# A change to a kernel

A Trainium2 kernel in raw Bass. Each change is traced through the code before it is run; then its result is given, and at the end why.

## The inputs

From the reference program:

~~~python
kernel_name = 'mk_macaron_d2_jaxref_r8_6a3c23'
~~~

The reference program's inputs, by name, type and shape:

~~~text
L0_attn_hidden_states: float32 [1, 1024, 512]
L0_attn_Wq: float32 [512, 4096]
L0_attn_bq: float32 [4096]
L0_attn_Wk: float32 [512, 4096]
L0_attn_bk: float32 [4096]
L0_attn_Wv: float32 [512, 4096]
L0_attn_bv: float32 [4096]
L0_attn_Wo: float32 [4096, 512]
L0_attn_bo: float32 [512]
L0_attn_gq: float32 [4096]
L0_attn_gk: float32 [4096]
L0_ffn_w12: float32 [1024, 512]
L0_ffn_b12: float32 [1024]
L0_ffn_w3: float32 [512, 512]
L0_ffn_b3: float32 [512]
L1_attn_Wq: float32 [4096, 512]
L1_attn_bq: float32 [4096]
L1_attn_Wk: float32 [1024, 512]
L1_attn_bk: float32 [1024]
L1_attn_Wv: float32 [1024, 512]
L1_attn_bv: float32 [1024]
L1_attn_Wo: float32 [512, 4096]
L1_attn_M: float32 [8, 128, 128]
L1_attn_z: float32 [8, 128]
L1_ffn_w_gate: float32 [1376, 512]
L1_ffn_w_up: float32 [1376, 512]
L1_ffn_w_down: float32 [512, 1376]
~~~

## The kernel

This version passes the check below. Parts that the changes do not touch are left out, as marked.

~~~python
from contextlib import ExitStack
import concourse.bass as bass
from concourse import mybir
F32 = mybir.dt.float32
F32R = mybir.dt.float32r
ALU = mybir.AluOpType
ACT = mybir.ActivationFunctionType
AX = mybir.AxisListType
P = 128
TOK = 1024
DM = 512
NT = TOK // P
KB = DM // P
HALF = 512
# ... lines 15 to 21 left out
HEADS = 32
HD = 128
INNER = HEADS * HD
GROUP = HALF // HD
NGROUPS = HEADS // GROUP
M0 = 512
MB0 = M0 // P
INTER = 1376
IB = (INTER + P - 1) // P
QSCALE = 128.0
ROUND = float(2 ** 23)
# ... lines 33 to 40 left out
def wait(eng, sem, value):
    if isinstance(value, int) and value <= 0:
        return
    eng.wait_ge(sem, value)
class Core:
# ... lines 46 to 53 left out
        self.ln = LayerNormBuffers(nc, ctx)
# ... lines 55 to 58 left out
    def open_attention(self, ctx):
# ... lines 60 to 66 left out
        cols = ctx.enter_context(nc.sbuf_tensor("cols", [P, whole(4 * HEADS + NT + 3 * GROUP)], F32))
        self.cols = {n: cols[:, i * HEADS:(i + 1) * HEADS] for i, n in enumerate(("bq", "bk", "gq", "gk"))}
# ... lines 69 to 95 left out
    def bank(self, b):
        return self.ps[b // 2][:, (b % 2) * HALF:(b % 2 + 1) * HALF]
# ... lines 98 to 108 left out
class Prefetch:
# ... lines 110 to 136 left out
    def low(self, eng, engine):
        eng.wait_ge(self.s_hi, 1)
        engine.tensor_tensor(self.first.lo[:, :self.n], self.first.raw[:, :self.n],
                                     self.first.hi[:, :self.n], ALU.subtract).then_inc(self.s_lo, 1)
# ... lines 141 to 162 left out
class LayerNormBuffers:
    def __init__(self, nc, ctx):
        def sb(name, shape, dt=F32):
            return ctx.enter_context(nc.sbuf_tensor(f"ln_{name}", shape, dt))
# ... lines 167 to 175 left out
class LayerNorm:
    STEPS = NT + 3
    def __init__(self, core, ctx, tag, banks, prefetch, ahead, ahead_at=NT, keep=None, sign=1.0):
        self.ahead_at, self.keep, self.sign = ahead_at, keep, sign
        self.prefetch, self.first_products = prefetch, ahead(core)
        self.core, self.nc, self.banks, b = core, core.nc, banks, core.ln
        self.stats, self.meanvar, self.var, self.sd, self.r0, self.corr, self.rstd, self.xn, self.hi, self.lo = (
            b.stats, b.meanvar, b.var, b.sd, b.r0, b.corr, b.rstd, b.xn, b.hi, b.lo)
        def sem(name):
            return core.semaphore(f"{tag}_ln_{name}")
# ... lines 186 to 205 left out
    def normalise(self, v, k):
        nc = self.nc
        t = k - 2
        if 0 <= t < NT:
            v.wait_ge(self.s_rstd, t + 1)
            wait(v, self.s_T, t - 1)
            nc.vector.tensor_scalar(self.xn[:, t % 2, :], self.core.x[:, t, :], self.meanvar[:, t, 0:1],
                                    self.rstd[:, t:t + 1], ALU.subtract, ALU.mult).then_inc(self.s_xn, 1)
# ... lines 214 to 216 left out
    def low(self, v, t):
        v.wait_ge(self.s_hi, t + 1)
        self.nc.vector.tensor_tensor(self.lo[:, :, t * P:(t + 1) * P], self._psum(t),
                                     self.hi[:, :, t * P:(t + 1) * P], ALU.subtract).then_inc(self.s_lo, 1)
# ... lines 221 to 229 left out
    def newton(self, pool, k):
        nc = self.nc
        t = k - 1
        if 0 <= t < NT:
            c = slice(t, t + 1)
            pool.wait_ge(self.s_r0, t + 1)
            nc.gpsimd.tensor_tensor(self.corr[:, c], self.var[:, c], self.r0[:, c], ALU.mult).then_inc(self.s_corr, 1)
# ... lines 237 to 304 left out
def product(nc, out, pairs, start=True, stop=True, more=False):
    terms = []
    for (sh, sl), (mh, ml) in pairs:
        terms.append((sh, mh))
        if ml is not None:
            terms.append((sh, ml))
        if sl is not None:
            terms.append((sl, mh))
    for n, (s, m) in enumerate(terms):
        last = nc.tensor.matmul(out, s, m, start=(start and n == 0), stop=(stop and n == len(terms) - 1),
                                skip_group_check=more)
    return last
def setup_block(core, ins, following, ahead):
    nc, ln = core.nc, core.ln
    SIZE = NT // NH
    with ExitStack() as ctx:
# ... lines 321 to 348 left out
        def _(v):
# ... lines 350 to 354 left out
            def variances(i):
                c = batch(i)
                v.wait_ge(s_aggr, SIZE * (i + 1))
                nc.vector.tensor_scalar(ln.var[:, c], ln.meanvar[:, c, 1], LN_EPS, None, ALU.add).then_inc(s_var, 1)
            def roots(i):
# ... lines 360 to 363 left out
                nc.vector.tensor_tensor(ln.corr[:, c], ln.var[:, c], ln.r0[:, c], ALU.mult).then_inc(s_corr, 1)
                v.wait_ge(s_corr, 2 * i + 1)
                nc.vector.scalar_tensor_tensor(out=ln.corr[:, c], in0=ln.corr[:, c], scalar=-0.5, in1=ln.r0[:, c],
                                               op0=ALU.mult, op1=ALU.mult).then_inc(s_corr, 1)
                v.wait_ge(s_corr, 2 * i + 2)
                nc.vector.scalar_tensor_tensor(out=ln.rstd[:, c], in0=ln.corr[:, c], scalar=1.5, in1=ln.r0[:, c],
                                               op0=ALU.add, op1=ALU.mult).then_inc(s_rstd, 1)
            def normalise(t):
                v.wait_ge(s_rstd, t // SIZE + 1)
                wait(v, s_T, t - 1)
                nc.vector.tensor_scalar(ln.xn[:, t % 2, :], core.x[:, t, :], ln.meanvar[:, t, 0:1],
                                        ln.rstd[:, t:t + 1], ALU.subtract, ALU.mult).then_inc(s_xn, 1)
            def low(t):
                v.wait_ge(s_hi, t + 1)
                nc.vector.tensor_tensor(ln.lo[:, :, t * P:(t + 1) * P], psum(t), ln.hi[:, :, t * P:(t + 1) * P],
                                        ALU.subtract).then_inc(s_lo, 1)
# ... lines 380 to 440 left out
def ffn0_block(core, ins, tag, following, ahead, weights=None):
    nc = core.nc
    x, xT = core.x, core.ln
    with ExitStack() as ctx:
        def sb(name, shape, dt=F32):
            return ctx.enter_context(nc.sbuf_tensor(f"{tag}_{name}", shape, dt))
        def sem(name):
            return core.semaphore(f"{tag}_{name}")
        prefetch = ValuePrefetch(core, tag, weights, following[0]) if weights else Prefetch(core, ctx, tag, following)
        ln = LayerNorm(core, ctx, tag, (6, 7), prefetch, ahead, keep=weights.xT if weights else None)
# ... lines 451 to 465 left out
        biased, down_done, added, left_in = sem("biased"), sem("down_done"), sem("added"), sem("left_in")
# ... lines 467 to 471 left out
        def _(sp):
# ... lines 473 to 482 left out
            if weights:
                for n in core.cols:
                    sp.dma_start(core.cols[n], ins[n]).then_inc(core.cols_in, 16)
# ... lines 486 to 493 left out
        def _(pool):
            pool.wait_ge(b3_in, 16)
            nc.gpsimd.tensor_tensor(b3[:], b3[:], core.half.broadcast_to([P, DM]), ALU.mult).then_inc(biased, 1)
            pool.wait_ge(biased, 1)
            for u, (mb, th) in enumerate(units):
                nc.gpsimd.tensor_tensor(x[:, u, :], x[:, u, :], b3[:], ALU.add).then_inc(biased, 1)
# ... lines 500 to 509 left out
        def _(v):
            for u, (mb, th) in enumerate(units):
                x1, x2 = core.bank(2 * (u % 2)), core.bank(2 * (u % 2) + 1)
                if th == 0 and mb + 1 < MB0:
                    v.wait_ge(w_hi_done, mb + 1)
                    nxt = w[(mb + 1) % 2]
                    nc.vector.tensor_tensor(nxt.lo[:], nxt.raw[:], nxt.hi[:], ALU.subtract).then_inc(w_lo_done, 1)
# ... lines 517 to 529 left out
            for k in range(ln.STEPS):
                ln.vector_first(v, k)
                if k < NT:
                    v.wait_ge(down_done, k + 1)
                    v.wait_ge(biased, k + 2)
                    nc.vector.scalar_tensor_tensor(out=x[:, k, :], in0=core.bank(4 + k % 2), scalar=0.5,
                                                   in1=x[:, k, :], op0=ALU.mult, op1=ALU.add).then_inc(added, 1)
                    v.wait_ge(added, k + 1)
# ... lines 538 to 569 left out
        def _(pe):
# ... lines 571 to 578 left out
            def down(k, blocks):
                s = slice(k * P, (k + 1) * P)
                return product(nc, core.bank(4 + k % 2), [
                    ((h_hi[:, m, s], h_lo[:, m, s]), (w3_hi[:, m, :], w3_lo[:, m, :])) for m in blocks],
                    start=blocks[0] == 0, stop=blocks[-1] == MB0 - 1)
# ... lines 584 to 588 left out
            for k in range(ln.STEPS):
                if k < NT:
                    pe.wait_ge(h_lo_done, NH * (MB0 - 1) + k * P // HALF + 1)
                    wait(pe, added, k - 1)
                    down(k, range(MB0 - 1 if k < 2 else 0, MB0)).then_inc(down_done, 1)
                ln.tensor(pe, k)
def qkv_block(core, ins, scratch, values):
    nc = core.nc
    with ExitStack() as ctx:
        def sb(name, shape, dt=F32):
            return ctx.enter_context(nc.sbuf_tensor(f"qkv_{name}", shape, dt))
        def sem(name):
            return core.semaphore(f"qkv_{name}")
        QUADS, UNITS, EARLY, WITHIN, BODY = 4, 8, 5, 1, 6
# ... lines 603 to 607 left out
        LAST = NGROUPS * QUADS
# ... lines 609 to 645 left out
        stored, q_stored = ([sem(f"{n}{i}") for i in range(4)] for n in ("stored", "q_stored"))
# ... lines 647 to 677 left out
        def res_free(eng, g, j, kind):
            wait(eng, sq_done, square(g, j - 1, kind) + 1 if j else square(g - 1, QUADS - 1, kind) + 1)
            if is_query(j):
                wait(eng, stored[kind], nth(g, j) * 16)
# ... lines 682 to 697 left out
        def _(sp):
# ... lines 699 to 702 left out
            def store(g, j, kind):
# ... lines 704 to 712 left out
                else:
                    dst = there("k")
                    sp.wait_ge(c_done[kind], g * QUADS + j + 1)
                    sp.dma_start(dst, res[kind][:]).then_inc(stored[kind], 16)
# ... lines 717 to 725 left out
            def body(g):
# ... lines 727 to 754 left out
                if is_last(g):
                    for kind in range(4):
                        sp.wait_ge(stored[kind], 16)
                        sp.wait_ge(q_stored[kind], 32)
                    sp.wait_ge(p3_done, LAST)
# ... lines 760 to 765 left out
            for i in range(4):
                sp.wait_ge(stored[i], NGROUPS * 2 * 16)
# ... lines 768 to 772 left out
        def _(pool):
            def sums_of_weights(g, j, fourth):
# ... lines 775 to 777 left out
                if fourth:
                    wait(pool, late_lo, c)
                    pool.wait_ge(s_made, c * 4 + 3)
                    nc.gpsimd.tensor_tensor(s[3], a12, s[1], ALU.subtract).then_inc(s_made, 1)
# ... lines 782 to 784 left out
                nc.gpsimd.tensor_tensor(s[0], a21, a22, ALU.add).then_inc(s_made, 1)
                nc.gpsimd.tensor_tensor(s[2], a11, a21, ALU.subtract).then_inc(s_made, 1)
                pool.wait_ge(s_made, c * 4 + 1)
                nc.gpsimd.tensor_tensor(s[1], s[0], a11, ALU.subtract).then_inc(s_made, 1)
            def add_square(g, j, kind):
# ... lines 790 to 793 left out
                nc.gpsimd.tensor_tensor(part, part, sq[square(0, j, kind) % 4], ALU.add).then_inc(acc_done, 1)
            def add_output_bias(t):
                pool.wait_ge(bo_in, 16)
                nc.gpsimd.tensor_tensor(core.x[:, t, :], core.x[:, t, :], bo, ALU.add).then_inc(bo_added, 1)
# ... lines 798 to 828 left out
        def _(act):
# ... lines 830 to 848 left out
            def shared(g, j, kind):
                n, m = nth(g, j), square(g, j, kind)
                act.wait_ge(c_done[kind], g * QUADS + j + 1)
                if is_query(j):
                    wait(act, q_stored[kind], n * 32)
                    nc.scalar.activation(q_hi[kind][:], res[kind][:], ACT.Copy,
                                         scale=gain_now[:, head(j, kind):head(j, kind) + 1]).then_inc(q_hi_done, 1)
# ... lines 856 to 933 left out
            for t in range(AHEAD):
                c = slice(t, t + 1)
                act.wait_ge(bias_done, t + 1)
                nc.scalar.activation(core.acc[:, t, :], core.ps[t][:], ACT.Exp, bias=core.nbias[:, c],
                                     scale=core.rq[:, c], accum_out=core.sums[:, c])
        @block.vector
        def _(v):
# ... lines 941 to 964 left out
            def evict(g, j, kind, bank, kept):
                res_free(v, g, j, kind)
                nc.vector.tensor_tensor(res[kind][:], bank, kept, ALU.add).then_inc(c_done[kind], 1)
# ... lines 968 to 982 left out
            def keep_u2(g, j):
# ... lines 984 to 986 left out
                nc.vector.tensor_scalar(u2[j % 2], e_bank(j), bias_now[j % 2][:, head(j, C12):head(j, C12) + 1], None,
                                        ALU.add).then_inc(u2_kept, 1)
# ... lines 989 to 992 left out
            def evict_values(g, u):
# ... lines 994 to 997 left out
                nc.vector.tensor_tensor(v_res[u % 2][:], values_bank(g, u), bv[:], ALU.add).then_inc(v_res_done, 1)
            def factors():
                v.wait_ge(sums_done, 1)
                nc.vector.tensor_scalar(ms, SUMS_BANK[:, 0:2 * NT].rearrange("p (a t) -> p a t", a=2),
                                        1.0 / INNER, RMS_EPS, ALU.mult, ALU.add).then_inc(ms_done, 1)
# ... lines 1003 to 1005 left out
                nc.vector.tensor_tensor(corr, ms, r0, ALU.mult).then_inc(rs_done, 1)
                v.wait_ge(rs_done, 2)
                nc.vector.tensor_tensor(corr, corr, r0, ALU.mult).then_inc(rs_done, 1)
                v.wait_ge(rs_done, 3)
                nc.vector.tensor_scalar(corr, corr, -0.5, 1.5, ALU.mult, ALU.add).then_inc(rs_done, 1)
                v.wait_ge(rs_done, 4)
                nc.vector.tensor_tensor(rs, r0, corr, ALU.mult).then_inc(rs_done, 1)
                v.wait_ge(rs_done, 5)
                nc.vector.tensor_scalar(core.rq, rs[:, 0, :], float(HD) ** -0.5, None,
                                        ALU.mult).then_inc(rms_done, 1)
# ... lines 1016 to 1018 left out
            def first_key():
# ... lines 1020 to 1024 left out
                nc.vector.tensor_tensor(core.kn, core.k_raw, core.rk[:], ALU.mult).then_inc(kn_done, 1)
# ... lines 1026 to 1028 left out
            def first_maxima():
                for t in range(AHEAD):
# ... lines 1031 to 1034 left out
                    nc.vector.tensor_scalar(core.nbias[:, c], core.maxes[:, c], core.rq[:, c], -1.0,
                                            ALU.mult, ALU.mult).then_inc(bias_done, 1)
            f = [[of_raw(k, h) for h in range(NH)] for k in (0, 2)]
            def low_right(k, h, n):
                b = (slice(None), slice(k, k + 2), slice(h * HALF, (h + 1) * HALF))
                v.wait_ge(t_hi_done, n)
                nc.vector.tensor_tensor(t_lo[b], of_raw(k, h), t_hi[b], ALU.subtract).then_inc(t_lo_done, 1)
            nc.vector.tensor_tensor(f[0][0], f[0][1], f[0][0], ALU.subtract).then_inc(t_made, 1)
            v.wait_ge(core.cols_in, 16 * len(core.cols))
            nc.vector.tensor_tensor(gain, gain, core.cols["gk"], ALU.mult).then_inc(gain_done, 1)
            v.wait_ge(t_made, 1)
            nc.vector.tensor_tensor(f[0][1], f[1][1], f[0][1], ALU.subtract).then_inc(t_made, 1)
# ... lines 1047 to 1050 left out
            nc.vector.tensor_tensor(f[1][1], f[1][1], f[0][0], ALU.subtract).then_inc(t_made, 1)
# ... lines 1052 to 1056 left out
            def body(g):
                for j in range(QUADS):
# ... lines 1059 to 1068 left out
                    if j == 0 and is_first(g):
                        v.wait_ge(t_made, 3)
                        nc.vector.tensor_tensor(f[1][0], f[1][0], f[1][1], ALU.subtract).then_inc(t_made, 1)
# ... lines 1072 to 1116 left out
        def _(pe):
# ... lines 1118 to 1151 left out
            def sums():
                pe.wait_ge(acc_done, 2 + LAST * 4)
# ... lines 1154 to 1220 left out
def attention_block(core, ins, scratch, following, ahead):
# ... lines 1222 to 1227 left out
    with ExitStack() as ctx:
        def sb(name, shape, dt=F32):
            return ctx.enter_context(nc.sbuf_tensor(f"at_{name}", shape, dt))
        def sem(name):
            return core.semaphore(f"at_{name}")
# ... lines 1233 to 1255 left out
        s_wo, s_added = sem("wo_done"), sem("added")
        prefetch = Prefetch(core, ctx, "at", following)
        ln = LayerNorm(core, ctx, "at", (2, 3), prefetch, ahead)
# ... lines 1259 to 1315 left out
        def _(pool):
            def part_lo(dst, a, b, done, count, arrived):
                pool.wait_ge(arrived, count)
                nc.gpsimd.tensor_tensor(dst, a, b, ALU.subtract).then_inc(done, 1)
            def k_norm(h):
                pool.wait_ge(k_in, h * 16)
                wait(pool, k_hi, h - 1)
                nc.gpsimd.tensor_tensor(kn[:], k_raw[:], rk, ALU.mult).then_inc(kn_done, 1)
# ... lines 1324 to 1348 left out
        def _(act):
# ... lines 1350 to 1357 left out
            def step(i, l):
                p = BODY * i + l
                if l % 4 == OUT_LAG % 4 and exists(i, l, OUT_LAG):
# ... lines 1361 to 1363 left out
                    nc.scalar.activation(y2[jp][0][:], core.bank(PV_BANK), ACT.Copy).then_inc(s_y_hi, 1)
# ... lines 1365 to 1375 left out
                if exists(i, l) and not made_ahead(i, l):
                    act.wait_ge(s_bias, p + 1)
                    wait(act, s_T, 2 * (p - 4) + 2)
                    nc.scalar.activation(probs[l % 4], scores(l)[:], ACT.Exp, bias=nbias[:, l % 4:l % 4 + 1],
                                         scale=rq[:, l % NT:l % NT + 1], accum_out=sums[:, l % 4:l % 4 + 1])\
# ... lines 1381 to 1402 left out
        def _(v):
            def step(i, l):
                p = BODY * i + l
                if l % 4 == OUT_LAG % 4 and exists(i, l, OUT_LAG):
                    J, jp, _, _ = lagging(i, l, OUT_LAG)
                    v.wait_ge(s_y_hi, J + 1)
                    nc.vector.tensor_tensor(y2[jp][1][:], core.bank(PV_BANK), y2[jp][0][:], ALU.subtract)\
                        .then_inc(s_y_lo, 1)
                if exists(i, l) and not made_ahead(i, l):
# ... lines 1412 to 1414 left out
                    nc.vector.tensor_scalar(nbias[:, l % 4:l % 4 + 1], maxes[:, l % 4:l % 4 + 1],
                                            rq[:, l % NT:l % NT + 1], -1.0, ALU.mult, ALU.mult)\
                        .then_inc(s_bias, count(i, l))
                if exists(i, l, T_LAG):
                    q = p - T_LAG
                    _, jp, _, w = lagging(i, l, T_LAG)
                    for b in range(2):
                        v.wait_ge(s_pT_hi, 2 * q + b + 1)
                        out = (slice(None), slice(4 * b, 4 * b + 4), slice(w * P, (w + 1) * P))
                        nc.vector.tensor_tensor(
                            pT2[jp][1][out], T_BANKS[:, b * HALF:(b + 1) * HALF].rearrange("p (k n) -> p k n", k=4),
                            pT2[jp][0][out], ALU.subtract).then_inc(s_pT_lo, 1)
# ... lines 1427 to 1430 left out
                if exists(i, l, WO_LAG):
# ... lines 1432 to 1438 left out
                    nc.vector.scalar_tensor_tensor(out=x[:, tile, :], in0=core.bank(WO_BANK), scalar=rsums[:, c:c + 1],
                                                   in1=x[:, tile, :], op0=ALU.mult, op1=ALU.add)\
# ... lines 1441 to 1449 left out
        def _(pe):
            def step(i, l):
                p = BODY * i + l
                if exists(i, l) and not made_ahead(i, l):
# ... lines 1454 to 1464 left out
                    s = slice(qt * P, (qt + 1) * P)
                    for n in range(NH):
                        m = slice(n * HALF, (n + 1) * HALF)
                        last = product(nc, scores(l)[:, m], [((qh[:, s], ql[:, s]), (kh[:, m], kl[:, m]))])
# ... lines 1469 to 1479 left out
                if exists(i, l, WO_LAG):
# ... lines 1481 to 1486 left out
                    s = slice(w * P, (w + 1) * P)
                    product(nc, core.bank(WO_BANK), [((y2[jp][0][:, s], y2[jp][1][:, s]),
                                                      (o2[hp][0][:], o2[hp][1][:]))]).then_inc(s_wo, 1)
                if exists(i, l, PV_LAG):
# ... lines 1491 to 1500 left out
                    for n, (a, b, k) in enumerate(terms):
                        last = nc.tensor.matmul(core.bank(PV_BANK), a[:, k, :], b[:, k, :], start=(c == 0 and n == 0),
# ... lines 1503 to 1511 left out
class Truncation:
    def __init__(self, core, ctx, tag):
        self.nc = nc = core.nc
        def sb(name):
            return ctx.enter_context(nc.sbuf_tensor(f"{tag}_{name}", [P, 2, HALF], F32))
        def sem(name):
            return core.semaphore(f"{tag}_{name}")
        self.clipped, self.mag, self.sign, self.near, self.over = (
            sb(n) for n in ("clipped", "magnitude", "sign", "nearest", "over"))
        self.s_clip, self.s_mag, self.s_sign, self.s_near, self.s_over, self.s_floor, self.s_out = (
            sem(n) for n in ("clip_done", "magnitude_done", "sign_done", "nearest_done", "over_done", "floor_done",
                             "trunc_done"))
    def clip(self, v, n):
        s = n % 2
        self.nc.vector.tensor_scalar(self.clipped[:, s, :], self.clipped[:, s, :], -QSCALE, QSCALE - 1,
                                     ALU.max, ALU.min).then_inc(self.s_clip, 1)
    def magnitude(self, act, n, scale=1.0):
        s = n % 2
        act.wait_ge(self.s_clip, n + 1)
        wait(act, self.s_out, n - 1)
        self.nc.scalar.activation(self.mag[:, s, :], self.clipped[:, s, :], ACT.Abs, scale=scale)\
            .then_inc(self.s_mag, 1)
        self.nc.scalar.activation(self.sign[:, s, :], self.clipped[:, s, :], ACT.Sign).then_inc(self.s_sign, 1)
    def nearest(self, v, n):
        s = n % 2
        v.wait_ge(self.s_mag, n + 1)
        wait(v, self.s_out, n - 1)
        self.nc.vector.tensor_scalar(self.near[:, s, :], self.mag[:, s, :], ROUND, ROUND, ALU.add, ALU.subtract)\
            .then_inc(self.s_near, 1)
        v.wait_ge(self.s_near, n + 1)
        self.nc.vector.tensor_tensor(self.over[:, s, :], self.near[:, s, :], self.mag[:, s, :], ALU.is_gt)\
            .then_inc(self.s_over, 1)
    def lower(self, engine, eng, n):
        s = n % 2
        eng.wait_ge(self.s_over, n + 1)
        engine.tensor_tensor(self.near[:, s, :], self.near[:, s, :], self.over[:, s, :], ALU.subtract)\
            .then_inc(self.s_floor, 1)
    def signed(self, engine, eng, n, out):
        s = n % 2
        eng.wait_ge(self.s_floor, n + 1)
        eng.wait_ge(self.s_sign, n + 1)
        engine.tensor_tensor(out, self.near[:, s, :], self.sign[:, s, :], ALU.mult).then_inc(self.s_out, 1)
def ffn1_block(core, ins, tag, following=None, ahead=None, out=None):
    nc = core.nc
    x, xT = core.x, core.ln
    with ExitStack() as ctx:
        def sb(name, shape, dt=F32):
            return ctx.enter_context(nc.sbuf_tensor(f"{tag}_{name}", shape, dt))
        def sem(name):
            return core.semaphore(f"{tag}_{name}")
        prefetch = Prefetch(core, ctx, tag, following) if out is None else None
        ln = LayerNorm(core, ctx, tag, (4, 5, 2, 3), prefetch, ahead, sign=-1.0) if out is None else None
        tr = Truncation(core, ctx, tag)
        w = [core.first, Chunk(nc, ctx, f"{tag}_w", raw=core.second_raw)]
        wd = [sb(f"wd{i}", [P, DM]) for i in range(2)]
        wd_hi, wd_lo = sb("wd_hi", [P, IB, DM], F32R), sb("wd_lo", [P, IB, DM], F32R)
        sig = sb("sig", [P, 2, HALF])
        silu = sb("silu", [P, 2, HALF])
        inter = sb("inter", [P, IB, TOK], F32R)
        q8 = sb("q8", [P, 2, HALF])
        w_in = [sem(f"w_in{i}") for i in range(2)]
        wd_in = [sem(f"wd_in{i}") for i in range(2)]
        w_hi_done, w_lo_done, wd_hi_done, wd_lo_done = (
            sem(n) for n in ("w_hi_done", "w_lo_done", "wd_hi_done", "wd_lo_done"))
        up_done, sig_done, silu_done, prod_done = (
            sem(n) for n in ("up_done", "sig_done", "silu_done", "prod_done"))
# ... lines 1578 to 1588 stand in the diff
                if b >= 2:
                    wait(sp, w_lo_done, b - 2)
                    sp.dma_start(w[b % 2].raw[:], ins["wgu"][b]).then_inc(w_in[b % 2], 16)
                wait(sp, wd_lo_done, b - 1)
                sp.dma_start(wd[b % 2][:], ins["wdT"][b]).then_inc(wd_in[b % 2], 16)
            if out is None:
                sp.dma_start(core.ln.spare[:, 0:KVH], ins["bq1T"]).then_inc(bq_in, 16)
                sp.wait_ge(up_done, UP_UNITS - 1)
                sp.wait_ge(w_lo_done, IB - 1)
# ... lines 1598 to 1607 stand in the diff
                pool.wait_ge(wd_hi_done, b + 1)
                nc.gpsimd.tensor_tensor(wd_lo[:, b, :], wd[b % 2][:], wd_hi[:, b, :], ALU.subtract)\
                    .then_inc(wd_lo_done, 1)
                for th in range(NH):
                    tr.lower(nc.gpsimd, pool, NH * b + th)
                    tr.signed(nc.gpsimd, pool, NH * b + th, inter[:, b, th * HALF:(th + 1) * HALF])
            for k in range(NT):
                if k < LAST:
                    tr.lower(nc.gpsimd, pool, UP_UNITS + k)
                if ln and k >= 1:
                    ln.variance(pool, k - 1)
                if k < LAST:
                    wait(pool, added, k - 1)
                    tr.signed(nc.gpsimd, pool, UP_UNITS + k, q8[:, k % 2, :])
                if ln and k >= 1:
                    ln.newton(pool, k)
# ... lines 1624 to 1626 left out
        def _(act):
# ... lines 1628 to 1631 left out
            for n in range(UP_UNITS + 1):
                if n < UP_UNITS:
                    b, th = n // NH, n % NH
                    if th == 0:
                        if b + 1 < IB:
                            w_split(b + 1)
                        act.wait_ge(wd_in[b % 2], 16 * (b // 2 + 1))
                        nc.scalar.activation(wd_hi[:, b, :], wd[b % 2][:], ACT.Copy).then_inc(wd_hi_done, 1)
                    wait(act, up_done, n)
                    wait(act, silu_done, n - 1)
                    nc.scalar.activation(sig[:, n % 2, :], up_bank(n, 0), ACT.Sigmoid, scale=1.0 / QSCALE)\
                        .then_inc(sig_done, 1)
                if n >= 1:
                    tr.magnitude(act, n - 1)
            if out is None:
                prefetch.high(act)
            def centred(t):
                act.wait_ge(ln.s_aggr, t + 1)
                wait(act, ln.s_T, t - 1)
                nc.scalar.activation(ln.xn[:, t % 2, :], x[:, t, :], ACT.Identity, scale=-1.0,
                                     bias=ln.meanvar[:, t, 0:1]).then_inc(centred_done, 1)
            def scaled(t, done, n):
                act.wait_ge(done, n)
# ... lines 1655 to 1661 stand in the diff
                    if k >= 2:
                        scaled(k - 2, ln.s_rstd, k - 1)
# ... lines 1664 to 1669 stand in the diff
                ln.high(act, LAST + 2)
                act.wait_ge(last_var, 1)
                nc.scalar.activation(ln.sd[:, LAST:NT], ln.var[:, LAST:NT], ACT.Sqrt).then_inc(ln.s_sd, 1)
                centred(LAST)
                scaled(LAST, last_rstd, 1)
                ln.high(act, LAST + 3)
                nc.scalar.preload_act_table(ACT.Exp)
        @block.vector
        def _(v):
            def w_split(b):
                v.wait_ge(w_hi_done, b)
                nc.vector.tensor_tensor(w[b % 2].lo[:], w[b % 2].raw[:], w[b % 2].hi[:], ALU.subtract)\
                    .then_inc(w_lo_done, 1)
            for n in range(UP_UNITS + 1):
                if n < UP_UNITS:
                    b, th = n // NH, n % NH
                    if th == 0 and b + 1 < IB:
                        w_split(b + 1)
                    v.wait_ge(sig_done, n + 1)
                    nc.vector.scalar_tensor_tensor(out=silu[:, n % 2, :], in0=up_bank(n, 0),
                                                   scalar=1.0 / QSCALE, in1=sig[:, n % 2, :],
                                                   op0=ALU.mult, op1=ALU.mult).then_inc(silu_done, 1)
                    v.wait_ge(silu_done, n + 1)
                    wait(v, tr.s_sign, n - 1)
                    nc.vector.tensor_tensor(tr.clipped[:, n % 2, :], up_bank(n, 1),
                                            silu[:, n % 2, :], ALU.mult).then_inc(prod_done, 1)
                    v.wait_ge(prod_done, n + 1)
                    tr.clip(v, n)
                if n >= 1:
                    tr.nearest(v, n - 1)
            def add(t):
                v.wait_ge(tr.s_out, UP_UNITS + t + 1)
                nc.vector.scalar_tensor_tensor(out=x[:, t, :], in0=q8[:, t % 2, :], scalar=0.5, in1=x[:, t, :],
                                               op0=ALU.mult, op1=ALU.add).then_inc(added, 1)
            def clip(k):
                v.wait_ge(down_done, k + 1)
                wait(v, tr.s_sign, UP_UNITS + k - 1)
                nc.vector.tensor_scalar(tr.clipped[:, k % 2, :], core.bank(6 + k % 2), -1.0,
                                        (QSCALE - 1) / QSCALE, ALU.max, ALU.min).then_inc(tr.s_clip, 1)
            def moments(t):
                v.wait_ge(added, t + 1)
                ln.moments(v, t)
            def last_factor():
                c = slice(LAST, NT)
                nc.vector.tensor_scalar(ln.var[:, c], ln.meanvar[:, c, 1], LN_EPS, None, ALU.add)\
                    .then_inc(last_var, 1)
                ln.low(v, NT - 4)
                ln.vector_first(v, NT)
                v.wait_ge(ln.s_r0, NT)
                nc.vector.tensor_tensor(ln.corr[:, c], ln.var[:, c], ln.r0[:, c], ALU.mult).then_inc(last_corr, 1)
                v.wait_ge(last_corr, 1)
                nc.vector.scalar_tensor_tensor(out=ln.corr[:, c], in0=ln.corr[:, c], scalar=0.5, in1=ln.r0[:, c],
                                               op0=ALU.mult, op1=ALU.mult).then_inc(last_corr, 1)
# ... lines 1723 to 1729 stand in the diff
                if ln and k == LAST:
                    moments(k - 1)
                tr.nearest(v, UP_UNITS + k)
                if ln and 1 <= k < LAST:
                    moments(k - 1)
                if ln and 3 <= k < LAST:
                    ln.low(v, k - 3)
                if ln and k >= 1:
                    ln.vector_first(v, k)
                if k == LAST:
# ... lines 1740 to 1745 stand in the diff
                last_factor()
                for t in range(NT - 3, NT):
                    ln.low(v, t)
        @block.tensor
        def _(pe):
            for n in range(1, UP_UNITS):
                b, th = n // NH, n % NH
                s = slice(th * HALF, (th + 1) * HALF)
                wait(pe, w_lo_done, b)
                wait(pe, prod_done, n - 2)
                for part in range(2):
                    last = product(nc, up_bank(n, part), [
# ... lines 1758 to 1766 stand in the diff
            for k in range(2):
                down(k, range(IB - 1))
            pe.wait_ge(wd_lo_done, IB)
# ... lines 1770 to 1775 stand in the diff
            if ln:
                ln.first_part(pe, 0, 1)
                ln.transposed(pe, NT - 3)
                ln.first_part(pe, 1, 2)
                ln.transposed(pe, NT - 2)
                ln.first_part(pe, 2, KB)
                ln.transposed(pe, NT - 1)
def retrieval_block(core, ins, following, ahead):
    nc = core.nc
    x, xT = core.x, core.ln
    with ExitStack() as ctx:
        def sb(name, shape, dt=F32):
            return ctx.enter_context(nc.sbuf_tensor(f"rt_{name}", shape, dt))
        def sem(name):
            return core.semaphore(f"rt_{name}")
        prefetch = Prefetch(core, ctx, "rt", following)
        ln = LayerNorm(core, ctx, "rt", (6, 7), prefetch, ahead)
# ... lines 1793 to 1797 left out
        wo = [sb(f"wo{i}", [P, 2, DM]) for i in range(WO_RING)]
        wo_hi, wo_lo = sb("wo_hi", [P, KVH, DM], F32R), sb("wo_lo", [P, KVH, DM], F32R)
# ... lines 1800 to 1802 left out
        ret_hi, ret_lo = sb("ret_hi", [P, KVH, TOK], F32R), sb("ret_lo", [P, KVH, TOK], F32R)
# ... lines 1804 to 1816 left out
        y_done, added = sem("y_done"), sem("added")
# ... lines 1818 to 1820 left out
        def tok(n):
            return slice(n % NH * HALF, (n % NH + 1) * HALF)
        def wo_sum(h):
            return wo[(2 * h + 1) % WO_RING][:, 0, :]
        def nd_bank(m, pair):
            return core.bank(2 + 2 * (m % 2) + pair).rearrange("p (t n) -> p t n", t=2)
# ... lines 1827 to 1840 left out
        def _(pool):
            def w_low(h):
                i, raw = h % RING, raws[h % 2]
                pool.wait_ge(w_hi_done, h)
                nc.gpsimd.tensor_tensor(w[i].lo[:, :HEADW], raw[:, :HEADW], w[i].hi[:, :HEADW], ALU.subtract)\
                    .then_inc(w_lo_done, 1)
            w_low(1)
            for n in range(UNITS):
                h, th = n // NH, n % NH
                pool.wait_ge(sig_hi_done, n + 1)
                nc.gpsimd.tensor_tensor(sig_lo[:, n % 2, :], sig[:, n % 2, :], sig_hi[:, n % 2, :], ALU.subtract)\
# ... lines 1852 to 1854 left out
                nc.gpsimd.tensor_tensor(two[:, 0, :], two[:, 0, :], two[:, 1, :], ALU.add).then_inc(wo_pairs, 1)
# ... lines 1856 to 1861 left out
        def _(act):
# ... lines 1863 to 1868 left out
            for n in range(UNITS + LAG + 1):
                if n < UNITS:
# ... lines 1871 to 1874 left out
                    nc.scalar.activation(r[:, n % 2, :], core.bank(n % 2), ACT.Relu, bias=bq[:, h:h + 1])\
                        .then_inc(er_done, 1)
                m = n - LAG - 1
                if m >= 0:
                    act.wait_ge(ret_T, m + 1)
                    nc.scalar.activation(ret_hi[:, m // NH, tok(m)], core.bank(6 + m % 2), ACT.Copy)\
# ... lines 1881 to 1894 left out
        def _(v):
            for n in range(UNITS + LAG + 1):
                h, th = n // NH, n % NH
                if n < UNITS:
                    wait(v, q_done, n)
                    wait(v, sig_lo_done, n - 1)
                    nc.vector.tensor_scalar(sig[:, n % 2, :], core.bank(n % 2), bq[:, h:h + 1], 0.0,
                                            ALU.add, ALU.min).then_inc(neg_done, 1)
                m = n - LAG
                if 0 <= m < UNITS:
# ... lines 1905 to 1912 left out
                    for pair in range(2):
                        two = slice(2 * pair, 2 * pair + 2)
                        nc.vector.tensor_tensor(ret[:, m % 2, two, :], nd_bank(m, pair)[:, :, 0:HD],
                                                rden[:, m % 2, two].unsqueeze(2).broadcast_to([P, 2, HD]), ALU.mult)\
                            .then_inc(ret_done, 1)
                if n < UNITS:
                    v.wait_ge(er_done, n + 1)
                    nc.vector.tensor_tensor(sig[:, n % 2, :], sig[:, n % 2, :], r[:, n % 2, :], ALU.add)\
                        .then_inc(sig_done, 1)
                m = n - LAG - 1
                if m >= 0:
                    v.wait_ge(ret_hi_done, m + 1)
                    nc.vector.tensor_tensor(ret_lo[:, m // NH, tok(m)], core.bank(6 + m % 2),
                                            ret_hi[:, m // NH, tok(m)], ALU.subtract).then_inc(ret_lo_done, 1)
                if th == 1 and 1 <= h <= KVH:
                    v.wait_ge(wo_hi_done, h)
                    nc.vector.tensor_tensor(wo_lo[:, h - 1, :], wo_sum(h - 1), wo_hi[:, h - 1, :], ALU.subtract)\
                        .then_inc(wo_lo_done, 1)
                if th == 0 and 1 <= h <= KVH:
                    v.wait_ge(wo_pairs, NH * h)
                    nc.vector.tensor_tensor(wo_sum(h - 1), wo[2 * (h - 1) % WO_RING][:, 0, :], wo_sum(h - 1),
                                            ALU.add).then_inc(wo_summed, 1)
            for k in range(ln.STEPS):
                ln.vector_first(v, k)
                if k < NT:
                    v.wait_ge(y_done, k + 1)
                    nc.vector.tensor_tensor(x[:, k, :], core.bank(k % 2), x[:, k, :], ALU.add)\
                        .then_inc(added, 1)
                    v.wait_ge(added, k + 1)
                ln.vector(v, k)
        @block.tensor
        def _(pe):
            def project(t, heads):
                s = slice(t * P, (t + 1) * P)
                return product(nc, core.bank(t % 2), [
                    ((ret_hi[:, h, s], ret_lo[:, h, s]), (wo_hi[:, h, :], wo_lo[:, h, :])) for h in heads],
                    start=heads[0] == 0, stop=heads[-1] == KVH - 1)
            def num_den(m):
                pe.wait_ge(sig_lo_done, m + 1)
                wait(pe, ret_done, 2 * (m - 1))
                for t in range(TH):
                    s = slice(t * P, (t + 1) * P)
                    last = product(nc, nd_bank(m, t // 2)[:, t % 2, 0:MZ], [
                        ((sig_hi[:, m % 2, s], sig_lo[:, m % 2, s]), w[m // NH % RING].parts(KB * HD, MZ))])
                last.then_inc(nd_done, 1)
            def back(m):
                pe.wait_ge(ret_done, 2 * m + 2)
                wait(pe, ret_lo_done, m - 1)
                for t in range(TH):
                    last = nc.tensor.transpose(core.bank(6 + m % 2)[:, t * P:(t + 1) * P], ret[:, m % 2, t, :],
                                               core.ident[:])
                last.then_inc(ret_T, 1)
            for n in range(UNITS):
                wait(pe, w_lo_done, n // NH)
                wait(pe, er_done, n - 1)
                if n == 0:
                    continue
                product(nc, core.bank(n % 2), [
# ... lines 1971 to 1987 left out
            for k in range(ln.STEPS):
                if k < NT:
                    pe.wait_ge(ret_lo_done, UNITS - NH + k * P // HALF + 1)
                    wait(pe, added, k - 1)
# ... lines 1992 to 1995 left out
def macaron(nc, ins, out):
    scratch = {n: nc.dram_tensor(f"scratch_{n}", [HEADS, P, TOK], F32).ap() for n in ("k", "q_hi", "q_lo")}
# ... lines 1998 to 2001 left out
        core = Core(nc, ctx)
        setup_block(core, ins, following=tuple(ins["w12"][b] for b in range(3)), ahead=ffn0_first)
# ... lines 2004 to 2013 left out
        retrieval_block(core, ins, following=(ins["wgu"][0], ins["wgu"][1]), ahead=ffn1_first)
        ffn1_block(core, ins, "f1b", out=out)
def kernel(**inputs):
# ... lines 2017 to 2021 left out
    def blocks(w, n=P):
# ... lines 2023 to 2025 left out
    def cols(b):
        return c(b.reshape(-1, P).T)
    def padded(w):
        z = np.zeros((IB * P, w.shape[1]), w.dtype)
# ... lines 2030 to 2035 left out
    arrays = {
        "x": c(a["L0_attn_hidden_states"].reshape(TOK, DM)),
        "w12": paired(a["L0_ffn_w12"][:M0], a["L0_ffn_w12"][M0:]), "b12T": cols(a["L0_ffn_b12"]),
        "w3T": blocks(a["L0_ffn_w3"].T), "b3": c(a["L0_ffn_b3"]),
        "Wqk": c(np.stack([chunks(a["L0_attn_Wq"], 2 * HD), chunks(a["L0_attn_Wk"], 2 * HD)], axis=1)
                 .reshape(-1, P, KB * 2 * HD)), "Wv": chunks(a["L0_attn_Wv"]),
        "Wo": c(a["L0_attn_Wo"].reshape(HEADS, HD, DM)), "bo": c(a["L0_attn_bo"]),
# ... lines 2043 to 2058 left out
~~~

## The check

Each version is built for the chip and then run in the instruction-level simulator with its race detector on. The run must end, and the outputs must be finite and agree with the reference within bounds. A version can fail by a data race, a semaphore race, a deadlock, NaN or inf, wrong values, a read of memory that it has not written, or a refusal by the build. The simulator fills memory that was never written with NaN and refuses most reads of bytes that still belong to an earlier tile.

## Change 1, to the kernel above

~~~diff
--- before.py
+++ after.py
@@ -1578,11 +1578,19 @@
         down_done, added, stored = sem("down_done"), sem("added"), sem("stored")
         bq_in, centred_done, last_var, last_corr, last_rstd = (
             sem(n) for n in ("bq_in", "centred", "last_var_done", "last_corr_done", "last_rstd_done"))
+        part_clip, part_mag, part_sign, part_near, part_over, part_floor, part_out, part_added = (
+            sem(f"part_{n}") for n in ("clip", "mag", "sign", "near", "over", "floor", "out", "added"))
         block = core.open_block(ctx)
         UP_UNITS = IB * NH
         def up_bank(n, part):
             return core.bank((FFN1_BANK + 2 * n) % 6 + part)
         LAST = NT - 1
+        LAST_N = UP_UNITS + LAST
+        QUARTER = HALF // 2
+        def columns(c):
+            return slice(c * QUARTER, (c + 1) * QUARTER)
+        def part_bank(c):
+            return core.bank((7, 5)[c])[:, 0:QUARTER]
         @block.sync
         def _(sp):
             for b in range(IB):
@@ -1598,10 +1606,16 @@
                 prefetch.load(sp)
                 sp.wait_ge(bq_in, 16)
             else:
-                for t in range(NT):
+                for t in range(LAST - 1):
                     sp.wait_ge(added, t + 1)
                     sp.dma_start(out[t * P:(t + 1) * P, :], x[:, t, :]).then_inc(stored, 16)
-                sp.wait_ge(stored, 16 * NT)
+                sp.wait_ge(part_added, 1)
+                sp.dma_start(out[LAST * P:TOK, columns(0)], x[:, LAST, columns(0)]).then_inc(stored, 16)
+                sp.wait_ge(added, LAST)
+                sp.dma_start(out[(LAST - 1) * P:LAST * P, :], x[:, LAST - 1, :]).then_inc(stored, 16)
+                sp.wait_ge(part_added, 2)
+                sp.dma_start(out[LAST * P:TOK, columns(1)], x[:, LAST, columns(1)]).then_inc(stored, 16)
+                sp.wait_ge(stored, 16 * (NT + 1))
         @block.gpsimd
         def _(pool):
             for b in range(IB):
@@ -1655,7 +1669,7 @@
                 act.wait_ge(centred_done, t + 1)
                 nc.scalar.activation(ln.xn[:, t % 2, :], ln.xn[:, t % 2, :], ACT.Copy,
                                      scale=ln.rstd[:, t:t + 1]).then_inc(ln.s_xn, 1)
-            for k in range(NT):
+            for k in range(NT if ln else LAST):
                 tr.magnitude(act, UP_UNITS + k, scale=QSCALE)
                 if ln:
                     ln.high(act, k)
@@ -1664,6 +1678,12 @@
                     if k >= 1:
                         ln.root(act, k - 1)
                         centred(k - 1)
+            for c in range(0 if ln else 2):
+                act.wait_ge(part_clip, c + 1)
+                nc.scalar.activation(tr.mag[:, LAST % 2, columns(c)], tr.clipped[:, LAST % 2, columns(c)], ACT.Abs,
+                                     scale=QSCALE).then_inc(part_mag, 1)
+                nc.scalar.activation(tr.sign[:, LAST % 2, columns(c)], tr.clipped[:, LAST % 2, columns(c)],
+                                     ACT.Sign).then_inc(part_sign, 1)
             if ln:
                 ln.high(act, LAST + 1)
                 scaled(LAST - 1, ln.s_rstd, LAST)
@@ -1723,7 +1743,28 @@
                 v.wait_ge(last_corr, 2)
                 nc.vector.scalar_tensor_tensor(out=ln.rstd[:, c], in0=ln.corr[:, c], scalar=-1.5, in1=ln.r0[:, c],
                                                op0=ALU.add, op1=ALU.mult).then_inc(last_rstd, 1)
-            for k in range(NT):
+            def part_clipped(c):
+                v.wait_ge(down_done, LAST + 1 + c)
+                wait(v, tr.s_sign, LAST_N - 1)
+                nc.vector.tensor_scalar(tr.clipped[:, LAST % 2, columns(c)], part_bank(c), -1.0,
+                                        (QSCALE - 1) / QSCALE, ALU.max, ALU.min).then_inc(part_clip, 1)
+            def part_rest(c):
+                mag, near, over, sign = (b[:, LAST % 2, columns(c)] for b in (tr.mag, tr.near, tr.over, tr.sign))
+                v.wait_ge(part_mag, c + 1)
+                v.wait_ge(tr.s_out, LAST_N - 1)
+                nc.vector.tensor_scalar(near, mag, ROUND, ROUND, ALU.add, ALU.subtract).then_inc(part_near, 1)
+                v.wait_ge(part_near, c + 1)
+                nc.vector.tensor_tensor(over, near, mag, ALU.is_gt).then_inc(part_over, 1)
+                v.wait_ge(part_over, c + 1)
+                nc.vector.tensor_tensor(near, near, over, ALU.subtract).then_inc(part_floor, 1)
+                v.wait_ge(part_floor, c + 1)
+                v.wait_ge(part_sign, c + 1)
+                nc.vector.tensor_tensor(q8[:, LAST % 2, columns(c)], near, sign, ALU.mult).then_inc(part_out, 1)
+                v.wait_ge(part_out, c + 1)
+                nc.vector.scalar_tensor_tensor(out=x[:, LAST, columns(c)], in0=q8[:, LAST % 2, columns(c)], scalar=0.5,
+                                               in1=x[:, LAST, columns(c)], op0=ALU.mult, op1=ALU.add)\
+                    .then_inc(part_added, 1)
+            for k in range(NT if ln else LAST):
                 clip(k)
                 if k >= 1:
                     add(k - 1)
@@ -1740,6 +1781,12 @@
                     tr.lower(nc.vector, v, UP_UNITS + k)
                     tr.signed(nc.vector, v, UP_UNITS + k, q8[:, k % 2, :])
                     add(k)
+            if not ln:
+                part_clipped(0)
+                part_rest(0)
+                part_clipped(1)
+                add(LAST - 1)
+                part_rest(1)
             if ln:
                 moments(LAST)
                 v.wait_ge(ln.s_aggr, NT)
@@ -1758,9 +1805,9 @@
                         (w[b % 2].parts((part * KB + k) * P), (xT.hi[:, k, s], xT.lo[:, k, s]))
                         for k in range(KB)])
                 last.then_inc(up_done, 1)
-            def down(k, blocks):
-                return product(nc, core.bank(6 + k % 2), [
-                    ((inter[:, b, k * P:(k + 1) * P], None), (wd_hi[:, b, :], wd_lo[:, b, :])) for b in blocks],
+            def down(k, blocks, cols=slice(0, DM), bank=None):
+                return product(nc, bank or core.bank(6 + k % 2), [
+                    ((inter[:, b, k * P:(k + 1) * P], None), (wd_hi[:, b, cols], wd_lo[:, b, cols])) for b in blocks],
                     start=blocks[0] == 0, stop=blocks[-1] == IB - 1)
             pe.wait_ge(wd_lo_done, IB - 1)
             pe.wait_ge(tr.s_out, NH * (IB - 2) + 1)
@@ -1770,6 +1817,10 @@
             for k in range(NT):
                 wait(pe, tr.s_clip, UP_UNITS + k - 1)
                 pe.wait_ge(tr.s_out, NH * (IB - 1) + k * P // HALF + 1)
+                if k == LAST and not ln:
+                    for c in range(2):
+                        down(k, range(IB), columns(c), part_bank(c)).then_inc(down_done, 1)
+                    continue
                 down(k, range(IB - 1 if k < 2 else 0, IB)).then_inc(down_done, 1)
                 if ln and k >= 3:
                     ln.transposed(pe, k - 3)
~~~

### Trace

1. The hunks in order.
- Setup: eight new semaphores `part_*`; `LAST_N`, `QUARTER`, `columns(c)`; `part_bank(c)` is the first 256 columns of bank 7 or bank 5.
- Sync: full-row stores for t=0..5, then tile 7 columns(0), tile 6, tile 7 columns(1); the final wait is 16*(NT+1).
- Activation: without `ln` the magnitude loop shrinks to 7 trips; a new two-trip loop makes Abs and Sign per half of slot 1.
- Vector: new `part_clipped` and `part_rest`; the loop shrinks to 7 trips without `ln`; a tail of five calls.
- Tensor: `down` gains `cols` and `bank`; tile 7 without `ln` becomes two products with two `down_done` increments.

2. Constants. IB=(1376+127)//128=11 and UP_UNITS=22, taking NH=2 from TOK/HALF. LAST=7, so LAST_N=29. Slots for tile 7 are 29%2=1 in `Truncation` and 7%2=1 in `q8`, and the new code uses `LAST % 2`=1 for both. Both parities agree.

3. Semaphore room. The names are allocated in both ffn1 blocks, eight each. The Trainium skill gives 256 semaphores per core. `core.semaphore` and its recycling are in left-out lines, so the total cannot be formed; nothing printed shows an overflow.

4. Stores. `added` gains one per `add(t)`. The sync loop waits for 1..6 and stores six tiles. It then waits `part_added`>=1, `added`>=7 and `part_added`>=2, with one store each: 9 DMAs, 144 in all, equal to 16*(8+1). Could sharing `stored` mix completions? Its only wait is for the full total, so each DMA must have contributed all of its 16. The output areas are rows 896..1023 with columns 0..255 and 256..511, plus rows 768..895. They are disjoint and cover everything left. While the first half of `x[:, 7]` is being read by DMA, the vector queue writes only tile 6 and the other half.

5. Can the store order deadlock? The vector tail does `part_rest(0)` (`part_added`=1), then `add(6)` (`added`=7), then `part_rest(1)` (`part_added`=2). No vector wait depends on a store. Closed.

6. Tensor queue, k=6: it waits `s_clip`>=27, writes bank 6, and `down_done` becomes 7. At k=7: `wait(pe, tr.s_clip, 28)` and `s_out`>=20+896//512+1=22. The clips are 22 for units plus tiles 0..5, so 28 means clip(5), the last reader of bank 7, is complete. All 22 clips plus 7 tile clips make 29, so 28 is reachable. c=0 fills bank 7 and gives `down_done`=8; c=1 fills bank 5 and gives 9.

7. Is bank 5 still being read? It lies in the range used by `up_bank`, modulo 6. Its reader in this block is the product instruction on the vector engine. Vector waits `sig_done`>=n+1 before silu, `silu_done`>=n+1 before the product, and `prod_done`>=n+1 before `tr.clip`. Clips 23 onward follow the wait for `prod_done`>=22. The tensor queue's observation of `s_clip`>=28 therefore covers every reader. Tile 6 uses bank 6 and its clip touches bank 6 only, so no bank is shared with the bank 5 or 7 writes. Part 0 is read from bank 7 while part 1 is written in bank 5, again separate banks.

8. Accumulation flags. `down(k, range(IB), ...)` has blocks[0]=0 and blocks[-1]=10, so the first matmul starts and the last stops. Each half has its own bank, so one half's `first_mm` clear cannot hit the other. The early partial sums exist only for k<2. The output is [128,256] fp32, 1 KiB inside one bank; the moving operand is `wd_hi[:, b, cols]`, also 256 wide and of unchanged dtype. `wd_lo_done`>=IB was waited for before this loop. The `bank or ...` expression is given a nonempty access pattern; its Python truth value is not printed, but a fallback would need an empty or false object.

9. Vector loop k=6: clip(6) waits `down_done`>=7 and `s_sign`>=27; `add(5)` waits `s_out`>=28; nearest(28) makes `s_over`=29. Pool still runs k<7, so it lowers and signs n=28, giving `s_out`=29 and using `near` slot 0 and `q8` slot 0. `add(6)` waits 22+6+1=29, met exactly. The removed eighth vector trip contained the only lower/signed for n=29; no remaining wait needs `s_out`=30 or `s_clip`=30.

10. `part_clipped(c)` waits `down_done`>=8 or 9, and `s_sign`>=28. Clipped slot 1 was last read at n=27, whose Sign makes the 28th increment. Its Abs precedes it on the strict FIFO scalar queue. The clip bounds match the old `clip`. In the scalar loop, magnitude(28) waits `s_clip`>=29 and `s_out`>=27; both exist, so `s_mag`=29.

11. The new scalar loop waits only for `part_clip`. The old `magnitude(29)` also waited `s_out`>=28 before overwriting mag and sign slot 1. Is that protection lost? Readers of slot 1 are nearest(27) on vector (both instructions) and signed(27) on pool. The vector queue executed `v.wait_ge(tr.s_out, UP_UNITS + t + 1)` with t=5, that is 28, before issuing `part_clipped(0)`. `s_out`=28 follows lower(27), which waited `s_over`>=28, which followed `s_near`. So `part_clip`>=1 carries all three readers' completion. Closed by `add(5)`, standing before the tail.

12. `part_rest(0)` waits `part_mag`>=1 and `s_out`>=28. `near` and `over` slot 1 were last used by pool for n=27, covered by 28. Then each dependent pair has its wait: `part_near`, `part_over`, `part_floor` with `part_sign`, `part_out`. Thresholds are c+1 and each semaphore gains one per c from one engine. No old semaphore receives a second writer.

13. `q8` slot 1 is rewritten by vector; the last reader is add(5), earlier in the same vector queue. It is a write after a read; `part_mag` was obtained through `part_clip`, issued after that add. Pool's writing of slot 0 for n=28 touches another half of the buffer.

14. The halves: scalar's second trip writes mag and sign columns 256..511 where vector's `part_rest(0)` reads 0..255, and `part_clipped(1)` writes clipped columns 256..511 where scalar's first trip reads the first half. All are disjoint by `columns(c)`. `part_rest(1)` waits 2 on each. Each part buffer element is written before it is read.

15. Values: Abs with scale 128, rounding, subtraction of `over`, sign multiply, then 0.5*q8+x are the same operations as before, by column. All operands are SBUF tensors or one PSUM input on VectorE, so they are legal. With `ln` present the loops keep NT trips, `range(0)` is empty and `down` uses its defaults, so the first ffn1 block is unchanged.

16. Weighing: no count, bank, slot or column is found wrong. The riskiest new access is the scalar write of `tr.mag` and `tr.sign` slot 1 without its own `s_out` wait; the `add(5)` wait before `part_clip` closes it. The second is the matmul into bank 5, closed by `wait(pe, tr.s_clip, UP_UNITS + k - 1)`. What remains is the unseen semaphore supply. The forecast is that the version passes.

Verdict before the run: it passes the check (chance of passing: 90 in 100).

### Result

The version passed the check. It also gave the right result on a Trainium2 chip.

## Why change 1 passed

A near version failed with a data race:

~~~text
PsumBankConflict: PSUM bank conflict (core 0): DVE READ(ps3) and the earlier PE WRITE(ps3) both use PSUM bank 7, partitions 0-31, and nothing orders them: the earlier instruction is PE instruction #10856 and engine DVE is only synchronized with PE instructions through #10834.
Prior Instruction I-13488 :  PE Matmult out=[dt.float32@ps3_set+768:[[1024, 128], [1, 256]]] in=[dt.float32r@f1b_wd_lo_set+5376:[[5632, 128], [1, 256]], dt.float32r@f1b_inter_set+11136:[[11264, 128], [1, 128]]] start_tensor_calc=False stop_tensor_calc=True tile_size=(128, 128) tile_position=(0, 0)  update:S[f1b_down_done]++1
[cut]
~~~

From that version to this one:

~~~diff
--- before.py
+++ after.py
@@ -1590,4 +1590,6 @@
         def columns(c):
             return slice(c * QUARTER, (c + 1) * QUARTER)
+        def part_bank(c):
+            return core.bank((7, 5)[c])[:, 0:QUARTER]
         @block.sync
         def _(sp):
@@ -1745,5 +1747,5 @@
                 v.wait_ge(down_done, LAST + 1 + c)
                 wait(v, tr.s_sign, LAST_N - 1)
-                nc.vector.tensor_scalar(tr.clipped[:, LAST % 2, columns(c)], core.bank(6 + LAST % 2)[:, columns(c)], -1.0,
+                nc.vector.tensor_scalar(tr.clipped[:, LAST % 2, columns(c)], part_bank(c), -1.0,
                                         (QSCALE - 1) / QSCALE, ALU.max, ALU.min).then_inc(part_clip, 1)
             def part_rest(c):
@@ -1804,6 +1806,6 @@
                         for k in range(KB)])
                 last.then_inc(up_done, 1)
-            def down(k, blocks, cols=slice(0, DM)):
-                return product(nc, core.bank(6 + k % 2)[:, cols], [
+            def down(k, blocks, cols=slice(0, DM), bank=None):
+                return product(nc, bank or core.bank(6 + k % 2), [
                     ((inter[:, b, k * P:(k + 1) * P], None), (wd_hi[:, b, cols], wd_lo[:, b, cols])) for b in blocks],
                     start=blocks[0] == 0, stop=blocks[-1] == IB - 1)
@@ -1818,5 +1820,5 @@
                 if k == LAST and not ln:
                     for c in range(2):
-                        down(k, range(IB), columns(c)).then_inc(down_done, 1)
+                        down(k, range(IB), columns(c), part_bank(c)).then_inc(down_done, 1)
                     continue
                 down(k, range(IB - 1 if k < 2 else 0, IB)).then_inc(down_done, 1)
~~~

The easiest place to break was the vector read of tile 7's first half while TensorE still fills the second. `part_clipped(0)` waits only `down_done`>=8, so nothing orders it against the matmuls of c=1. `part_bank(c)` returns `core.bank((7, 5)[c])[:, 0:QUARTER]`, so that read is in bank 7 and the concurrent writes are in bank 5.

The near version read `core.bank(6 + LAST % 2)[:, columns(c)]` and wrote bank 7 for both halves. Its message names DVE READ(ps3) against the PE write at `ps3_set+768`, which is bank 7, columns 256..511, the second half. DVE was synchronized through #10834 and the write is #10856, 22 instructions later: 11 blocks times two terms, exactly the c=1 product. Disjoint columns did not help. The deciding rule is in the message and in the Trainium skill's PSUM page: two engines must be ordered by bank and 32-partition quadrant, not by address.

Moving half 1 to bank 5 adds no conflict with old readers: `wait(pe, tr.s_clip, UP_UNITS + k - 1)` is 28, past the 22 unit clips that follow every `up_bank` read. Harm from the near version on a chip is not run; the skill page says such collisions give error 1004 and wrong data.

The trace in hindsight. The forecast was right. Step 7 decided it: it separated the read of bank 7 from the write of bank 5 and drained bank 5's old readers through `s_clip`>=28; step 8 confirmed one bank per half. The ranking in step 16 put the `tr.mag` access first, whereas the near version's message shows that the bank split was the tight place. Step 2 took NH, step 3 the semaphore supply and step 8 the truth value of `bank or ...` without printed lines; the pass settles that the build accepts the semaphores and that the expression gives right values.

To carry over. When a PSUM result is split so that VectorE reads one part while TensorE writes the next, check that the parts lie in different banks (or quadrants), since disjoint columns do not separate them, and that the borrowed bank's last readers are waited for.
